# A change to a kernel

A Trainium2 kernel in Tile for eight cores. Each change is traced through the code before it is run; then its result is given, and at the end why.

## The inputs

From the reference program:

~~~python
kernel_name = 'mk_decoder_postln_d1_seqx_r8_0bf160'
~~~

The reference program's inputs, by name, type and shape, before any split over the cores:

~~~text
x: bfloat16 [8, 128, 512]
ctx_4096: bfloat16 [8, 128, 512]
mask_1x1xSxS2_ff0: bfloat16 [1, 1, 128, 128]
L0_xattn_q_proj_w: bfloat16 [4096, 512]
L0_xattn_k_proj_w: bfloat16 [1024, 512]
L0_xattn_v_proj_w: bfloat16 [1024, 512]
L0_xattn_o_proj_w: bfloat16 [512, 4096]
L0_xattn_q_norm_w: bfloat16 [128]
L0_xattn_k_norm_w: bfloat16 [128]
L0_ffn_gate_w: bfloat16 [513, 3]
L0_ffn_gate_b: bfloat16 [3]
L0_ffn_w1: bfloat16 [3, 512, 512]
L0_ffn_b1: bfloat16 [3, 512]
L0_ffn_w2: bfloat16 [3, 512, 512]
L0_ffn_b2: bfloat16 [3, 512]
~~~

## The kernel

This version passes the check below. Lines that stand in the diff are not repeated here, as marked.

~~~python
import numpy as np
import ml_dtypes
import concourse.bass as bass
from concourse import mybir
from concourse.kernels.custom_comms.mesh import (
    tile_mesh_allgather_device,
    tile_mesh_alltoall_device,
)
AX = ("core_a", "core_b", "hbm")
GROUPS = [list(range(8))]
ACT = mybir.ActivationFunctionType
ALU = mybir.AluOpType
X = mybir.AxisListType.X
BF = mybir.dt.bfloat16
F32 = mybir.dt.float32
def input_shard_spec():
    return {
        "x": (None, None, AX),
        "ctx_4096": (AX, None, None),
        "L0_xattn_q_proj_w": (AX, None),
        "L0_xattn_k_proj_w": (AX, None),
        "L0_xattn_v_proj_w": (AX, None),
        "L0_xattn_o_proj_w": (None, AX),
    }
def _constants():
    i = np.arange(128)
    eye = np.eye(128)
    block = np.where((i[:, None] % 16) == (i[None, :] % 16), 0.0, -1e30)
    cb = np.concatenate([eye, 2 * eye, block], axis=1).astype(ml_dtypes.bfloat16)
    ones = np.ones((128, 128))
    row0 = np.zeros((128, 128))
    row0[0] = 1
    vis = int(128 * 0.3)
    tv = np.zeros((128, 2))
    tv[vis:, 0] = 1.0 / ((128 - vis) * 512)
    tv[:vis, 1] = 1.0 / (vis * 512)
    cf = np.concatenate([ones, row0, tv], axis=1).astype(np.float32)
    return cb, cf
def kernel(tc, ins, outs):
    nc = tc.nc
    cb_np, cf_np = _constants()
    cb_dram = nc.inline_tensor(cb_np, name="consts_bf16")
    cf_dram = nc.inline_tensor(cf_np, name="consts_f32")
    x, ctx = ins["x"], ins["ctx_4096"]
    out = outs[0]
    with (
# ... lines 47 to 52 stand in the diff
                inst.ins, point.ins.name,
# ... lines 54 to 61 stand in the diff
        wk = pool.tile([128, 512], BF, name="wk")
        wv = pool.tile([128, 512], BF, name="wv")
        wq = pool.tile([128, 4, 512], BF, name="wq")
        wo = pool.tile([128, 4, 512], BF, name="wo")
        cf = pool.tile([128, 258], F32, name="cf")
        msk = pool.tile([128, 128], BF, name="msk")
        w1 = pool.tile([128, 3, 4, 512], BF, name="w1")
        w2 = pool.tile([128, 3, 4, 512], BF, name="w2")
        nw = pool.tile([128, 2], BF, name="nw")
        b1 = pool.tile([128, 3, 4], BF, name="b1")
        b2 = pool.tile([1, 3 * 512], BF, name="b2")
        gw = pool.tile([128, 4, 3], BF, name="gw")
# ... lines 74 to 132 stand in the diff
        sum1 = pool.tile([128, 4], F32, name="sum1")
# ... lines 134 to 442 stand in the diff
        nc.vector.tensor_scalar(ratio[:], rr[:, 1:2], 1e-8, None, ALU.add)
        nc.vector.reciprocal(ratio[:], ratio[:])
        nc.vector.tensor_tensor(ratio[:], ratio[:], rr[:, 0:1], ALU.mult)
        lg = pool.tile([128, 3], F32, name="lg")
# ... lines 447 to 468 stand in the diff
        nc.vector.tensor_tensor(cc[:, 0:2], p0[:, 1:3], p0[:, 0:2], ALU.is_gt)
        nc.vector.tensor_tensor(cc[:, 2:3], p0[:, 2:3], p0[:, 0:1], ALU.is_gt)
        rk = pool.tile([128, 3], F32, name="rk")
        nc.vector.tensor_tensor(rk[:, 0:1], cc[:, 0:1], cc[:, 2:3], ALU.add)
        nc.vector.scalar_tensor_tensor(rk[:, 1:2], cc[:, 1:2], 1.0, cc[:, 0:1], ALU.add, ALU.subtract)
        nc.vector.scalar_tensor_tensor(rk[:, 2:3], rk[:, 0:1], -1.0, rk[:, 1:2], ALU.mult, ALU.subtract)
        nc.vector.tensor_scalar(rk[:, 2:3], rk[:, 2:3], 3.0, None, ALU.add)
        g1 = pool.tile([128, 3], F32, name="g1")
        nc.vector.tensor_scalar(g1[:], rk[:], 0.0, tw[:, 0:1], ALU.is_equal, ALU.mult)
        g2 = pool.tile([128, 3], F32, name="g2")
# ... lines 479 to 499 stand in the diff
~~~

## The check

Each version is built for the chip and then run in the instruction-level simulator with its race detector on. The run must end, and the outputs must be finite and agree with the reference within bounds. A version can fail by a data race, a semaphore race, a deadlock, NaN or inf, wrong values, a read of memory that it has not written, or a refusal by the build. The simulator fills memory that was never written with NaN and refuses most reads of bytes that still belong to an earlier tile. Tile gives a tile its slot at its first write; tiles of one tag take their slots in the order in which the code first writes them, while other ready work may be reordered; a deadlock over slots is found when the kernel is built.

## Change 1, to the kernel above

~~~diff
--- before.py
+++ after.py
@@ -47,6 +47,11 @@
         tc.sbuf_pool(name="once", bufs=1) as pool,
         tc.sbuf_pool(name="work", bufs=3) as work,
         tc.psum_pool(name="ps", bufs=1) as ps,
+        tc.manual_schedule(
+            engines={
+                mybir.EngineType.PE, mybir.EngineType.Activation, mybir.EngineType.DVE, mybir.EngineType.SP,
+            }
+        ),
     ):
         def after(inst, point):
             tc.add_manual_dep(
@@ -54,8 +59,41 @@
                 mybir.DependencyInfo(mybir.DependencyClass.Sync, mybir.DependencyReason.DATA),
                 reason="spread the loads",
             )
-        def pst(name, dtype=F32, bufs=2, tag=None, shape=(128, 512)):
-            return ps.tile(list(shape), dtype, name=name, tag=tag, bufs=bufs)
+        def pst(name, tag):
+            bufs = {"q": 2, "s": 2, "t": 2, "o": 1, "x": 1, "m": 1}[tag]
+            return ps.tile([128, 512], BF if tag == "t" else F32, name=name, tag=tag, bufs=bufs)
+        def bft(name, tag):
+            if tag == "t":
+                return pst(name, tag)
+            bufs = {"q": 2, "s": 2, "o": 1, "x": 1, "m": 1}[tag]
+            return ps.tile([128, 1024], BF, name=name, tag=tag, bufs=bufs)
+        chain = [None]
+        def pl(inst):
+            if chain[0] is not None:
+                tc.add_manual_dep(
+                    inst.ins, chain[0].name,
+                    mybir.DependencyInfo(mybir.DependencyClass.NoSync, mybir.DependencyReason.DATA),
+                    reason="Pool order",
+                )
+            chain[0] = inst.ins
+            return inst
+        def send(kind, dst, src, stream):
+            def go():
+                if kind == "gather":
+                    tile_mesh_allgather_device(
+                        tc, dst, src, "R p f -> S p R f", replica_groups=GROUPS, stream=stream
+                    )
+                else:
+                    tile_mesh_alltoall_device(tc, dst, src, replica_groups=GROUPS, stream=stream)
+            if chain[0] is None:
+                go()
+            else:
+                with tc.issue_after(chain[0]):
+                    go()
+            for ins in reversed(nc.cur_bb.bb.instructions):
+                if isinstance(ins, mybir.InstRemoteDMABroadcastHostgenTriggerAnt):
+                    chain[0] = ins
+                    break
         cb = pool.tile([128, 384], BF, name="cb")
         xs = pool.tile([128, 8, 64], BF, name="xs")
         cx = pool.tile([128, 512], BF, name="cx")
@@ -74,59 +112,38 @@
         gl = pool.tile([1, 6], BF, name="gl")
         nc.sync.dma_start(out=xs[:], in_=x.rearrange("b c l -> c b l"))
         nc.scalar.dma_start(out=cb[:], in_=cb_dram[:, :])
-        nc.scalar.dma_start(out=cx[:], in_=ctx[0])
-        nc.sync.dma_start(out=wk[:], in_=ins["L0_xattn_k_proj_w"][:, :])
-        nc.sync.dma_start(out=wv[:], in_=ins["L0_xattn_v_proj_w"][:, :])
+        nc.sync.dma_start(out=cx[:], in_=ctx[0])
+        nc.scalar.dma_start(out=wk[:], in_=ins["L0_xattn_k_proj_w"][:, :])
+        nc.scalar.dma_start(out=wv[:], in_=ins["L0_xattn_v_proj_w"][:, :])
         nc.sync.dma_start(
             out=wq[:], in_=ins["L0_xattn_q_proj_w"].rearrange("(h d) i -> d h i", h=4)
         )
-        def late_loads(first, second):
-            after(
-                nc.sync.dma_start(
-                    out=wo[:], in_=ins["L0_xattn_o_proj_w"].rearrange("(a n) j -> n a j", a=4)
-                ),
-                first,
-            )
-            nc.sync.dma_start(out=nw[:, 0:1], in_=ins["L0_xattn_q_norm_w"][:].unsqueeze(1))
-            nc.sync.dma_start(out=nw[:, 1:2], in_=ins["L0_xattn_k_norm_w"][:].unsqueeze(1))
-            nc.sync.dma_start(out=msk[:], in_=ins["mask_1x1xSxS2_ff0"][0, 0])
-        def ffn_loads(point):
-            for dst, src in ((w1, "L0_ffn_w1"), (w2, "L0_ffn_w2")):
-                for e in (0, 2, 1):
-                    after(
-                        nc.sync.dma_start(
-                            out=dst[:, e], in_=ins[src][e].rearrange("(k p) f -> p k f", p=128)
-                        ),
-                        point,
-                    )
-            for dst, src in (
-                (cf[:], cf_dram[:, :]),
-                (b1[:], ins["L0_ffn_b1"].rearrange("e (k p) -> p e k", p=128)),
-                (b2[:], ins["L0_ffn_b2"][:, :].flatten().unsqueeze(0)),
-                (gw[:], ins["L0_ffn_gate_w"][0:512, :].rearrange("(k p) e -> p k e", p=128)),
-                (gl[:, 0:3], ins["L0_ffn_gate_w"][512:513, :]),
-                (gl[:, 3:6], ins["L0_ffn_gate_b"][:].unsqueeze(0)),
-            ):
-                after(nc.sync.dma_start(out=dst, in_=src), point)
+        nc.sync.dma_start(out=nw[:, 0:1], in_=ins["L0_xattn_q_norm_w"][:].unsqueeze(1))
+        nc.sync.dma_start(out=nw[:, 1:2], in_=ins["L0_xattn_k_norm_w"][:].unsqueeze(1))
+        nc.sync.dma_start(out=msk[:], in_=ins["mask_1x1xSxS2_ff0"][0, 0])
+        def load(dst, src_ap, point):
+            after(nc.sync.dma_start(out=dst, in_=src_ap), point)
         ident, ident2, block = cb[:, 0:128], cb[:, 128:256], cb[:, 256:384]
         ones_f, row0_f, tv = cf[:, 0:128], cf[:, 128:256], cf[:, 256:258]
-        epst = pool.tile([128, 1], F32, name="epst")
-        nc.vector.memset(epst[:], 1e-5)
-        mhalf = pool.tile([128, 1], F32, name="mhalf")
-        nc.gpsimd.memset(mhalf[:], -0.5)
+        mhalf = pool.tile([128, 8], F32, name="mhalf")
+        nc.vector.memset(mhalf[:], -0.5)
+        base_e = pool.tile([128, 3], F32, name="base_e")
+        nc.vector.memset(base_e[:], float(np.e))
         ones_row = pool.tile([1, 128], BF, name="ones_row")
         nc.vector.memset(ones_row[:], 1.0)
         ones_col = pool.tile([128, 1], BF, name="ones_col")
         nc.vector.memset(ones_col[:], 1.0)
-        nc.scalar.preload_act_table_set("natural_log_exp_and_others")
-        def rstd_act(dst, src, scale, tmp):
-            nc.scalar.activation(tmp, src, ACT.Ln, bias=epst[:], scale=scale)
-            nc.scalar.activation(dst, tmp, ACT.Exp, scale=-0.5)
+        nc.scalar.preload_act_table_set("exp_and_others")
         xr = pool.tile([128, 4, 8, 16], BF, name="xr")
         nc.vector.tensor_copy(xr[:], xs[:].rearrange("c n (g l) -> c g n l", g=4))
         xrf = xr[:].rearrange("c g n l -> c g (n l)")
         def xg(g):
             return xrf[:, g, :]
+        def transposes(src, name, tag):
+            t = bft(name, tag)
+            for k in range(4):
+                nc.tensor.transpose(t[:, 128 * k : 128 * (k + 1)], src(k), ident)
+            return t[:, 0:512].rearrange("p (k d) -> p k d", k=4)
         sm = pool.tile([128, 4, 128], F32, name="sm")
         nmx = pool.tile([128, 4], F32, name="nmx")
         p1 = pool.tile([128, 4, 128], BF, name="p1")
@@ -134,309 +151,372 @@
         r1 = pool.tile([128, 4], F32, name="r1")
         pn1 = pool.tile([128, 4, 128], BF, name="pn1")
         pt1 = pool.tile([128, 512], BF, name="pt1")
-        xt = pool.tile([128, 512], BF, name="xt")
+        xt = pool.tile([128, 4, 128], BF, name="xt")
         ysend = pool.tile([128, 8, 64], BF, name="ysend")
         grs = []
         for hf in range(2):
-            gr = pst(f"gr{hf}", tag="s", shape=(128, 256))
+            gr = pst(f"gr{hf}", "s")
             for g in (0, 1):
                 nc.tensor.matmul(
                     gr[:, 128 * g : 128 * (g + 1)], xg(2 * hf + g), xg(2 * hf + g), start=True, stop=True
                 )
             grs.append(gr)
+        cxt = pool.tile([128, 4, 128], BF, name="cxt")
+        cx_ps = transposes(lambda k: cx[:, 128 * k : 128 * (k + 1)], "cx_ps", "o")
+        nc.scalar.copy(cxt[:], cx_ps)
+        cxa = pool.tile([128, 8, 512], BF, name="cxa")
+        send("gather", cxa[:], cxt[:].rearrange("p k t -> p (k t)"), "ctx")
+        cxa_v = cxa[:].rearrange("p r (k t) -> p r k t", k=4)
+        xt_ps = transposes(xg, "xt_ps", "t")
         for hf in range(2):
             hs = slice(2 * hf, 2 * hf + 2)
             nc.vector.scalar_tensor_tensor(
-                sm[:, hs, :], grs[hf][:].rearrange("p (g m) -> p g m", g=2), float(1.0 / np.sqrt(128.0)),
-                block.unsqueeze(1).broadcast_to([128, 2, 128]), ALU.mult, ALU.add,
+                sm[:, hs, :], grs[hf][:, 0:256].rearrange("p (g m) -> p g m", g=2),
+                float(1.0 / np.sqrt(128.0)), block.unsqueeze(1).broadcast_to([128, 2, 128]),
+                ALU.mult, ALU.add,
             )
             nc.vector.tensor_reduce(nmx[:, hs], sm[:, hs, :], X, ALU.max, negate=True)
             for g in (2 * hf, 2 * hf + 1):
                 nc.scalar.activation(
                     p1[:, g, :], sm[:, g, :], ACT.Exp, bias=nmx[:, g : g + 1], accum_out=sum1[:, g : g + 1]
                 )
-        xt_ps = pst("xt_ps", BF, tag="t")
-        for g in range(4):
-            nc.tensor.transpose(xt_ps[:, 128 * g : 128 * (g + 1)], xg(g), ident)
-        nc.scalar.copy(xt[:], xt_ps[:])
+        nc.vector.tensor_copy(xt[:], xt_ps)
+        wkv = pool.tile([128, 4, 256], BF, name="wkv")
+        wk_ps = transposes(lambda k: wk[:, 128 * k : 128 * (k + 1)], "wk_ps", "m")
+        wv_ps = transposes(lambda k: wv[:, 128 * k : 128 * (k + 1)], "wv_ps", "o")
+        y_pss, pt_pss = [], []
+        for hf in range(2):
+            y_ps = pst(f"y_ps{hf}", "q")
+            nc.tensor.matmul(
+                y_ps[:, 0:256], ident2, xrf[:, 2 * hf : 2 * hf + 2].rearrange("c g f -> c (g f)"),
+                start=True, stop=False,
+            )
+            y_pss.append(y_ps)
         for hf in range(2):
             hs = slice(2 * hf, 2 * hf + 2)
-            cs = slice(256 * hf, 256 * (hf + 1))
-            y_ps = pst(f"y_ps{hf}", tag="q", shape=(128, 256))
-            nc.tensor.matmul(
-                y_ps[:], ident2, xrf[:, hs].rearrange("c g f -> c (g f)"), start=True, stop=False
-            )
             nc.vector.reciprocal(r1[:, hs], sum1[:, hs])
-            pt_ps = pst(f"pt_ps{hf}", BF, tag="t", shape=(128, 256))
             for g in (2 * hf, 2 * hf + 1):
                 nc.vector.tensor_scalar(pn1[:, g, :], p1[:, g, :], r1[:, g : g + 1], None, ALU.mult)
+        nc.scalar.copy(wkv[:, :, 0:128], wk_ps)
+        for hf in range(2):
+            pt_ps = bft(f"pt_ps{hf}", "t")
+            for g in (2 * hf, 2 * hf + 1):
                 nc.tensor.transpose(pt_ps[:, 128 * (g % 2) : 128 * (g % 2 + 1)], pn1[:, g, :], ident)
-            nc.vector.tensor_copy(pt1[:, cs], pt_ps[:])
+            nc.vector.tensor_copy(pt1[:, 256 * hf : 256 * (hf + 1)], pt_ps[:, 0:256])
+        for hf in range(2):
             for g in (2 * hf, 2 * hf + 1):
-                sl = slice(128 * (g % 2), 128 * (g % 2 + 1))
                 gs = slice(128 * g, 128 * (g + 1))
-                nc.tensor.matmul(y_ps[:, sl], xt[:, gs], pt1[:, gs], start=False, stop=(g % 2 == 1))
-            y_out = ysend[:].rearrange("c n (g l) -> c g n l", g=4)[:, hs]
-            y_in = y_ps[:].rearrange("c (g n l) -> c g n l", g=2, n=8)
+                nc.tensor.matmul(
+                    y_pss[hf][:, 128 * (g % 2) : 128 * (g % 2 + 1)], xt[:, g, :], pt1[:, gs],
+                    start=False, stop=(g % 2 == 1),
+                )
+            y_out = ysend[:].rearrange("c n (g l) -> c g n l", g=4)[:, 2 * hf : 2 * hf + 2]
+            y_in = y_pss[hf][:, 0:256].rearrange("c (g n l) -> c g n l", g=2, n=8)
             if hf:
-                nc.vector.tensor_copy(y_out, y_in)
+                y_done = nc.vector.tensor_copy(y_out, y_in)
             else:
                 nc.scalar.copy(y_out, y_in)
+        nc.scalar.copy(wkv[:, :, 128:256], wv_ps)
         yr = pool.tile([128, 8, 64], BF, name="yr")
-        tile_mesh_alltoall_device(tc, yr[:], ysend[:], replica_groups=GROUPS, stream="y")
-        def transpose4(src, dst, name, eng):
-            t = pst(name, BF, tag="t")
-            for k in range(4):
-                nc.tensor.transpose(t[:, 128 * k : 128 * (k + 1)], src(k), ident)
-            if eng == "act":
-                return nc.scalar.copy(dst, t[:].rearrange("p (k d) -> p k d", k=4))
-            return nc.vector.tensor_copy(dst, t[:].rearrange("p (k d) -> p k d", k=4))
-        cxt = pool.tile([128, 4, 128], BF, name="cxt")
-        cx_done = transpose4(lambda k: cx[:, 128 * k : 128 * (k + 1)], cxt[:], "cx_ps", "dve")
-        late_loads(cx_done, cx_done)
-        cxa = pool.tile([128, 8, 512], BF, name="cxa")
-        tile_mesh_allgather_device(
-            tc, cxa[:], cxt[:].rearrange("p k t -> p (k t)"), "R p f -> S p R f",
-            replica_groups=GROUPS, stream="ctx",
-        )
-        cxa_v = cxa[:].rearrange("p r (k t) -> p r k t", k=4)
-        wkv = pool.tile([128, 4, 256], BF, name="wkv")
-        transpose4(lambda k: wk[:, 128 * k : 128 * (k + 1)], wkv[:, :, 0:128], "wk_ps", "act")
-        transpose4(lambda k: wv[:, 128 * k : 128 * (k + 1)], wkv[:, :, 128:256], "wv_ps", "dve")
-        wqm = pool.tile([128, 4], F32, name="wqm")
-        wqc = pool.tile([128, 4, 512], BF, name="wqc")
-        for h in range(4):
-            junkw = work.tile([128, 512], BF, name="junkw")
-            nc.scalar.activation(
-                junkw[:], wq[:, h, :], ACT.Copy, scale=1.0 / 512, accum_out=wqm[:, h : h + 1]
-            )
-            nc.vector.tensor_scalar(wqc[:, h, :], wq[:, h, :], wqm[:, h : h + 1], None, ALU.subtract)
+        send("a2a", yr[:], ysend[:], "y")
+        load(wo[:], ins["L0_xattn_o_proj_w"].rearrange("(a n) j -> n a j", a=4), y_done)
+        nwf = pool.tile([128, 1], F32, name="nwf")
+        nc.vector.tensor_scalar(nwf[:], nw[:, 0:1], float(1.0 / np.sqrt(128.0)), None, ALU.mult)
+        nc.vector.tensor_tensor(nwf[:], nwf[:], nw[:, 1:2], ALU.mult)
         wqt = pool.tile([128, 4, 4, 128], BF, name="wqt")
         for h in range(4):
-            transpose4(
-                lambda k, h=h: wqc[:, h, 128 * k : 128 * (k + 1)], wqt[:, h], f"wq_ps{h}",
-                "act" if h % 2 else "dve",
-            )
-        wot = pool.tile([128, 4, 4, 128], BF, name="wot")
-        for h in range(4):
-            transpose4(
-                lambda k, h=h: wo[:, k, 128 * h : 128 * (h + 1)], wot[:, h], f"wo_ps{h}",
-                "act" if h % 2 else "dve",
-            )
+            t = transposes(lambda k, h=h: wq[:, h, 128 * k : 128 * (k + 1)], f"wq_ps{h}", "t" if h % 2 else "m")
+            if h % 2:
+                nc.scalar.copy(wqt[:, h], t)
+            else:
+                nc.vector.tensor_copy(wqt[:, h], t)
         kv = pool.tile([128, 8, 256], BF, name="kv")
-        for bp in range(4):
-            kp = pst(f"kv_ps{bp}", tag="q")
+        ksq = pool.tile([128, 8], F32, name="ksq")
+        krs = pool.tile([128, 8], F32, name="krs")
+        kn = pool.tile([128, 8, 128], BF, name="kn")
+        kt = pool.tile([128, 8, 128], BF, name="kt")
+        def kv_proj(bp):
+            kp = pst(f"kv_ps{bp}", "q" if bp < 2 else "s")
             for j in range(2):
                 for k in range(4):
                     nc.tensor.matmul(
                         kp[:, 256 * j : 256 * (j + 1)], cxa_v[:, 2 * bp + j, k, :], wkv[:, k, :],
                         start=(k == 0), stop=(k == 3),
                     )
-            dst = kv[:, 2 * bp : 2 * bp + 2, :].rearrange("p b f -> p (b f)")
-            if bp % 2:
-                nc.scalar.copy(dst, kp[:])
-            else:
-                nc.vector.tensor_copy(dst, kp[:])
-        ksq = pool.tile([128, 8], F32, name="ksq")
-        for b in range(8):
-            junk = work.tile([128, 128], BF, name="junk")
-            nc.scalar.activation(junk[:], kv[:, b, 0:128], ACT.Square, accum_out=ksq[:, b : b + 1])
-        kln = pool.tile([128, 8], F32, name="kln")
-        krs = pool.tile([128, 8], F32, name="krs")
-        rstd_act(krs[:], ksq[:], 1.0 / 128, kln[:])
-        nwf = pool.tile([128, 1], F32, name="nwf")
-        nc.vector.tensor_scalar(
-            nwf[:], nw[:, 0:1], float(1.0 / np.sqrt(128.0)), None, ALU.mult
-        )
-        nc.vector.tensor_tensor(nwf[:], nwf[:], nw[:, 1:2], ALU.mult)
-        kn = pool.tile([128, 8, 128], BF, name="kn")
-        kt = pool.tile([128, 8, 128], BF, name="kt")
-        for b in range(8):
-            nc.vector.tensor_scalar(kn[:, b, :], kv[:, b, 0:128], krs[:, b : b + 1], None, ALU.mult)
-        for q in range(2):
-            t = pst(f"kt_ps{q}", BF, tag="t")
+            nc.scalar.copy(kv[:, 2 * bp : 2 * bp + 2, :].rearrange("p b f -> p (b f)"), kp[:])
+        def k_squares(bp):
+            for b in (2 * bp, 2 * bp + 1):
+                junk = work.tile([128, 128], BF, name="junk")
+                nc.vector.scalar_tensor_tensor(
+                    junk[:], kv[:, b, 0:128], 1.0 / 128, kv[:, b, 0:128], ALU.mult, ALU.mult,
+                    accum_out=ksq[:, b : b + 1],
+                )
+        def k_scale(q):
+            c4 = slice(4 * q, 4 * q + 4)
+            nc.vector.tensor_scalar(ksq[:, c4], ksq[:, c4], 1e-5, None, ALU.add)
+            pl(nc.gpsimd.tensor_tensor(krs[:, c4], ksq[:, c4], mhalf[:, 0:4], ALU.pow))
+            for b in range(4 * q, 4 * q + 4):
+                if b % 2:
+                    nc.scalar.activation(kn[:, b, :], kv[:, b, 0:128], ACT.Copy, scale=krs[:, b : b + 1])
+                else:
+                    nc.vector.tensor_scalar(kn[:, b, :], kv[:, b, 0:128], krs[:, b : b + 1], None, ALU.mult)
+        def k_transpose(q):
+            t = bft(f"kt_ps{q}", "t")
             for j in range(4):
                 nc.tensor.transpose(t[:, 128 * j : 128 * (j + 1)], kn[:, 4 * q + j, :], ident)
             nc.vector.tensor_scalar(
-                kt[:, 4 * q : 4 * q + 4, :].rearrange("p b t -> p (b t)"), t[:], nwf[:], None, ALU.mult
-            )
+                kt[:, 4 * q : 4 * q + 4, :].rearrange("p b t -> p (b t)"), t[:, 0:512], nwf[:], None, ALU.mult
+            )
+        wot = pool.tile([128, 4, 4, 128], BF, name="wot")
+        def wo_transpose(h):
+            t = transposes(lambda k: wo[:, k, 128 * h : 128 * (h + 1)], f"wo_ps{h}", "o" if h % 2 else "m")
+            if h % 2:
+                nc.scalar.copy(wot[:, h], t)
+            else:
+                nc.vector.tensor_copy(wot[:, h], t)
         def stats(src, name):
             st = pool.tile([128, 6], F32, name=name + "_st")
             nc.vector.bn_stats(st[:], src)
             mv = pool.tile([128, 2], F32, name=name + "_mv")
             nc.vector.bn_aggr(mv[:], st[:])
             return mv
+        def rstd(mv, name):
+            ve = pool.tile([128, 1], F32, name=name + "_ve")
+            rs = pool.tile([128, 1], F32, name=name + "_rs")
+            nc.vector.tensor_scalar(ve[:], mv[:, 1:2], 1e-5, None, ALU.add)
+            pl(nc.gpsimd.tensor_tensor(rs[:], ve[:], mhalf[:, 0:1], ALU.pow))
+            return rs
+        kv_proj(0)
         yrf = yr[:].rearrange("p r l -> p (r l)")
+        mv1 = stats(yrf, "ln1")
+        yc = pool.tile([128, 512], BF, name="yc")
+        nc.vector.tensor_scalar(yc[:], yrf, mv1[:, 0:1], None, ALU.subtract)
         yt = pool.tile([128, 4, 128], BF, name="yt")
-        transpose4(lambda k: yrf[:, 128 * k : 128 * (k + 1)], yt[:], "x1_ps", "dve")
-        ya = pool.tile([128, 8, 512], BF, name="ya")
-        tile_mesh_allgather_device(
-            tc, ya[:], yt[:].rearrange("p k t -> p (k t)"), "R p f -> S p R f",
-            replica_groups=GROUPS, stream="x1",
-        )
-        ya_v = ya[:].rearrange("p r (k t) -> p r k t", k=4)
-        mv1 = stats(yrf, "ln1")
-        va = pool.tile([128, 8, 1], F32, name="va")
+        yt_ps = transposes(lambda k: yc[:, 128 * k : 128 * (k + 1)], "yt_ps", "t")
+        yt_done = nc.vector.tensor_copy(yt[:], yt_ps)
         ev1 = pool.tile([128, 1], F32, name="ev1")
         nc.vector.tensor_scalar(ev1[:], mv1[:, 1:2], 1e-5, 1e-5, ALU.add, ALU.mult)
-        tile_mesh_allgather_device(
-            tc, va[:], ev1[:], "R p f -> S p R f", replica_groups=GROUPS, stream="var"
-        )
-        ln1 = pool.tile([128, 1], F32, name="ln1")
-        rs1 = pool.tile([128, 1], F32, name="rs1")
-        rstd_act(rs1[:], mv1[:, 1:2], 1.0, ln1[:])
+        ya = pool.tile([128, 8, 512], BF, name="ya")
+        send("gather", ya[:], yt[:].rearrange("p k t -> p (k t)"), "x1")
+        ya_v = ya[:].rearrange("p r (k t) -> p r k t", k=4)
+        va = pool.tile([128, 8, 1], F32, name="va")
+        send("gather", va[:], ev1[:], "var")
+        rs1 = rstd(mv1, "ln1")
+        kv_proj(1)
+        k_squares(0)
+        kv_proj(2)
+        k_squares(1)
+        k_scale(0)
+        wo_transpose(0)
+        wo_transpose(1)
+        kv_proj(3)
+        k_transpose(0)
+        wo_transpose(2)
+        k_squares(2)
+        wo_transpose(3)
+        k_squares(3)
+        k_scale(1)
+        woa = []
+        for h in range(4):
+            w = pool.tile([128, 8, 512], BF, name=f"woa{h}")
+            send("gather", w[:], wot[:, h].rearrange("p k n -> p (k n)"), f"wo{h}")
+            woa.append(w)
         x1f = pool.tile([128, 512], F32, name="x1f")
+        x1h = pool.tile([128, 512], BF, name="x1h")
+        x1l = pool.tile([128, 512], BF, name="x1l")
         nc.vector.tensor_scalar(x1f[:], yrf, mv1[:, 0:1], rs1[:], ALU.subtract, ALU.mult)
-        woa = []
-        for hp in range(2):
-            w = pool.tile([128, 8, 1024], BF, name=f"woa{hp}")
-            tile_mesh_allgather_device(
-                tc, w[:], wot[:, 2 * hp : 2 * hp + 2].rearrange("p h k n -> p (h k n)"),
-                "R p f -> S p R f", replica_groups=GROUPS, stream=f"wo{hp}",
-            )
-            woa.append(w[:].rearrange("p r (h n) -> p r h n", h=2))
-        xo = pst("xo", tag="x", bufs=1)
-        n_o = 0
-        for hp in range(2):
-            qt = pool.tile([128, 2, 8, 128], BF, name=f"qt{hp}")
-            q2 = pool.tile([128, 2, 8, 128], BF, name=f"q2{hp}")
-            for th in range(2):
-                for j in range(2):
-                    qp = pst(f"q_ps{hp}{th}{j}", tag="q")
-                    for k in range(4):
-                        nc.tensor.matmul(
-                            qp[:], wqt[:, 2 * hp + j, k, :], ya_v[:, 4 * th : 4 * th + 4, k, :],
-                            start=(k == 0), stop=(k == 3),
-                        )
-                    sl = slice(4 * th, 4 * th + 4)
-                    nc.vector.tensor_copy(qt[:, j, sl, :].rearrange("p b t -> p (b t)"), qp[:])
-                    qf = qt[:, j, sl, :].rearrange("p b t -> p (b t)")
-                    nc.gpsimd.tensor_tensor(
-                        q2[:, j, sl, :].rearrange("p b t -> p (b t)"), qf, qf, ALU.mult
-                    )
-            qs = pst(f"qs{hp}", tag="t", shape=(128, 16))
-            for b in range(8):
-                for j in range(2):
-                    c = 2 * b + j
-                    nc.tensor.matmul(qs[:, c : c + 1], q2[:, j, b, :], ones_col[:], start=True, stop=True)
-            qln = pool.tile([128, 16], F32, name=f"qln{hp}")
-            qrs = pool.tile([128, 16], F32, name=f"qrs{hp}")
-            qms = pool.tile([128, 16], F32, name=f"qms{hp}")
+        nc.vector.tensor_copy(x1h[:], x1f[:])
+        nc.vector.tensor_tensor(x1l[:], x1f[:], x1h[:], ALU.subtract)
+        xo = pst("xo", "x")
+        qts, q2s, sps, rqs, pes, smes, pns, pts = {}, {}, {}, {}, {}, {}, {}, {}
+        ots, oas = {}, {}
+        def u_q(u):
+            h, th = divmod(u, 2)
+            qp = pst(f"q_ps{u}", "q")
+            for k in range(4):
+                nc.tensor.matmul(
+                    qp[:], wqt[:, h, k, :], ya_v[:, 4 * th : 4 * th + 4, k, :], start=(k == 0), stop=(k == 3)
+                )
+            qt = work.tile([128, 512], BF, name="qt", bufs=4)
+            q2 = work.tile([128, 512], BF, name="q2", bufs=3)
+            nc.scalar.copy(qt[:], qp[:])
+            pl(nc.gpsimd.tensor_tensor(q2[:], qt[:], qt[:], ALU.mult))
+            qts[u], q2s[u] = qt, q2
+        def u_sumsq(u):
+            th = u % 2
+            qs = pst(f"qs{u}", "m")
+            for i in range(4):
+                nc.tensor.matmul(
+                    qs[:, i : i + 1], q2s[u][:, 128 * i : 128 * (i + 1)], ones_col[:], start=True, stop=True
+                )
+            qms = work.tile([128, 4], F32, name="qms")
             nc.vector.scalar_tensor_tensor(
-                qms[:].rearrange("p (b j) -> p b j", j=2), qs[:].rearrange("p (b j) -> p b j", j=2),
-                1.0 / 128, va[:].broadcast_to([128, 8, 2]), ALU.mult, ALU.add,
-            )
-            qrr = pool.tile([128, 16], F32, name=f"qrr{hp}")
-            nc.scalar.activation(qln[:], qms[:], ACT.Ln)
-            nc.scalar.activation(qrr[:], qln[:], ACT.Exp, scale=0.5)
-            nc.scalar.activation(qrs[:], qln[:], ACT.Exp, scale=-0.5)
-            ot = pool.tile([128, 8, 256], BF, name=f"ot{hp}")
-            for bp in range(4):
-                sp = pst(f"s_ps{hp}{bp}", tag="s")
-                for i in range(4):
-                    b, j = 2 * bp + i // 2, i % 2
-                    c = 4 * bp + i
-                    dg = work.tile([128, 128], BF, name="dg", bufs=6)
-                    nc.gpsimd.tensor_scalar(dg[:], ident, qrr[:, c : c + 1], None, ALU.mult)
-                    reg = sp[:, 128 * i : 128 * (i + 1)]
-                    nc.tensor.matmul(reg, qt[:, j, b, :], kt[:, b, :], start=True, stop=False)
-                    nc.tensor.matmul(reg, dg[:], msk[:], start=False, stop=True)
-                nm = work.tile([128, 4], F32, name="nm")
-                nc.vector.tensor_reduce(
-                    nm[:], sp[:].rearrange("p (i k) -> p i k", i=4), X, ALU.max, negate=True
-                )
-                nb = work.tile([128, 4], F32, name="nb")
-                nc.vector.tensor_tensor(nb[:], nm[:], qrs[:, 4 * bp : 4 * bp + 4], ALU.mult)
-                pe = work.tile([128, 4, 128], BF, name="pe")
-                sme = work.tile([128, 4], F32, name="sme")
-                for i in range(4):
-                    c = 4 * bp + i
-                    nc.scalar.activation(
-                        pe[:, i, :], sp[:, 128 * i : 128 * (i + 1)], ACT.Exp, bias=nb[:, i : i + 1],
-                        scale=qrs[:, c : c + 1], accum_out=sme[:, i : i + 1],
-                    )
-                rse = work.tile([128, 4], F32, name="rse")
-                nc.vector.reciprocal(rse[:], sme[:])
-                pn = work.tile([128, 4, 128], BF, name="pn")
-                for i in range(4):
-                    nc.vector.tensor_scalar(pn[:, i, :], pe[:, i, :], rse[:, i : i + 1], None, ALU.mult)
-                tp = pst(f"p_ps{hp}{bp}", BF, tag="t")
-                for i in range(4):
-                    nc.tensor.transpose(tp[:, 128 * i : 128 * (i + 1)], pn[:, i, :], ident)
-                pt = work.tile([128, 512], BF, name="pt")
-                nc.vector.tensor_copy(pt[:], tp[:])
-                op = pst(f"o_ps{hp}{bp}", tag="o", bufs=1)
-                for i in range(2):
-                    nc.tensor.matmul(
-                        op[:, 256 * i : 256 * (i + 1)], kv[:, 2 * bp + i, 128:256],
-                        pt[:, 256 * i : 256 * (i + 1)], start=True, stop=True,
-                    )
-                o_done = nc.scalar.copy(ot[:, 2 * bp : 2 * bp + 2, :].rearrange("p b f -> p (b f)"), op[:])
-                if (hp, bp) == (0, 2):
-                    ffn_loads(o_done)
-            oa = pool.tile([128, 8, 256], BF, name=f"oa{hp}")
-            tile_mesh_alltoall_device(tc, oa[:], ot[:], replica_groups=GROUPS, stream=f"o{hp}")
-            for r in range(8):
-                for j in range(2):
-                    nc.tensor.matmul(
-                        xo[:], oa[:, r, 128 * j : 128 * (j + 1)], woa[hp][:, r, j, :],
-                        start=(n_o == 0), stop=(n_o == 31),
-                    )
-                    n_o += 1
-        y2 = pool.tile([128, 512], F32, name="y2")
-        nc.vector.tensor_tensor(y2[:], xo[:], x1f[:], ALU.add)
-        mv2 = stats(y2[:], "ln2")
-        ln2 = pool.tile([128, 1], F32, name="ln2")
-        rs2 = pool.tile([128, 1], F32, name="rs2")
-        rstd_act(rs2[:], mv2[:, 1:2], 1.0, ln2[:])
-        x2b = pool.tile([128, 512], BF, name="x2b")
-        nc.vector.tensor_scalar(x2b[:], y2[:], mv2[:, 0:1], rs2[:], ALU.subtract, ALU.mult)
-        x2t = pool.tile([128, 4, 128], BF, name="x2t")
-        transpose4(lambda k: x2b[:, 128 * k : 128 * (k + 1)], x2t[:], "x2_ps", "dve")
-        x2f = pool.tile([128, 512], F32, name="x2f")
-        nc.vector.tensor_scalar(x2f[:], y2[:], mv2[:, 0:1], rs2[:], ALU.subtract, ALU.mult)
+                qms[:], qs[:, 0:4], 1.0 / 128, va[:, 4 * th : 4 * th + 4, 0], ALU.mult, ALU.add
+            )
+            rq = work.tile([128, 4], F32, name="rq")
+            pl(nc.gpsimd.tensor_tensor(rq[:], qms[:], mhalf[:, 0:4], ALU.pow))
+            rqs[u] = rq
+        def u_scores(u):
+            th = u % 2
+            sp = pst(f"s_ps{u}", "s")
+            for i in range(4):
+                nc.tensor.matmul(
+                    sp[:, 128 * i : 128 * (i + 1)], qts[u][:, 128 * i : 128 * (i + 1)], kt[:, 4 * th + i, :],
+                    start=True, stop=True,
+                )
+            sps[u] = sp
+        def u_softmax(u):
+            sl = work.tile([128, 4, 128], F32, name="sl", bufs=2)
+            for i in range(4):
+                nc.vector.scalar_tensor_tensor(
+                    sl[:, i, :], sps[u][:, 128 * i : 128 * (i + 1)], rqs[u][:, i : i + 1], msk[:],
+                    ALU.mult, ALU.add,
+                )
+            nm = work.tile([128, 4], F32, name="nm")
+            nc.vector.tensor_reduce(nm[:], sl[:], X, ALU.max, negate=True)
+            pe = work.tile([128, 4, 128], BF, name="pe")
+            sme = work.tile([128, 4], F32, name="sme")
+            for i in range(4):
+                nc.scalar.activation(
+                    pe[:, i, :], sl[:, i, :], ACT.Exp, bias=nm[:, i : i + 1], accum_out=sme[:, i : i + 1]
+                )
+            pes[u], smes[u] = pe, sme
+        def u_norm(u):
+            rse = work.tile([128, 4], F32, name="rse")
+            nc.vector.reciprocal(rse[:], smes[u][:])
+            pn = work.tile([128, 4, 128], BF, name="pn")
+            for i in range(4):
+                nc.vector.tensor_scalar(pn[:, i, :], pes[u][:, i, :], rse[:, i : i + 1], None, ALU.mult)
+            pns[u] = pn
+        def u_transpose(u):
+            tp = bft(f"p_ps{u}", "t")
+            for i in range(4):
+                nc.tensor.transpose(tp[:, 128 * i : 128 * (i + 1)], pns[u][:, i, :], ident)
+            pt = work.tile([128, 512], BF, name="pt")
+            nc.vector.tensor_copy(pt[:], tp[:, 0:512])
+            pts[u] = pt
+        def u_av(u):
+            h, th = divmod(u, 2)
+            if th == 0:
+                ots[h] = pool.tile([128, 8, 128], BF, name=f"ot{h}")
+            op = pst(f"o_ps{u}", "o")
+            for i in range(4):
+                nc.tensor.matmul(
+                    op[:, 128 * i : 128 * (i + 1)], kv[:, 4 * th + i, 128:256],
+                    pts[u][:, 128 * i : 128 * (i + 1)], start=True, stop=True,
+                )
+            done = nc.scalar.copy(
+                ots[h][:, 4 * th : 4 * th + 4, :].rearrange("p b t -> p (b t)"), op[:]
+            )
+            if th == 1:
+                oas[h] = pool.tile([128, 8, 128], BF, name=f"oa{h}")
+                send("a2a", oas[h][:], ots[h][:], f"o{h}")
+            return done
+        def o_proj(h, lo, hi):
+            for r in range(lo, hi):
+                nc.tensor.matmul(
+                    xo[:], oas[h][:, r, :], woa[h][:, r, :], start=False, stop=(h == 3 and r == 7)
+                )
+        u_q(0)
+        k_transpose(1)
+        u_q(1)
+        nc.tensor.matmul(xo[:], ident, x1h[:], start=True, stop=False)
+        nc.tensor.matmul(xo[:], ident, x1l[:], start=False, stop=False)
+        u_sumsq(0)
+        filler = {5: [(0, 0, 4)], 6: [(0, 4, 8)], 7: [(1, 0, 4)], 8: [(1, 4, 8)]}
+        ffn_loads = {
+            3: [(w1, "L0_ffn_w1", 2), (w1, "L0_ffn_w1", 0)],
+            4: [(w1, "L0_ffn_w1", 1), (w2, "L0_ffn_w2", 2)],
+            5: [(w2, "L0_ffn_w2", 0), (w2, "L0_ffn_w2", 1)],
+        }
+        for s in range(9):
+            if s + 1 < 8:
+                u_sumsq(s + 1)
+            if s < 8:
+                u_scores(s)
+            if s + 2 < 8:
+                u_q(s + 2)
+            if s < 8:
+                u_softmax(s)
+            for f in filler.get(s, ()):
+                o_proj(*f)
+            if s >= 1:
+                u_norm(s - 1)
+                u_transpose(s - 1)
+                done = u_av(s - 1)
+                for dst, src_name, e in ffn_loads.get(s, ()):
+                    load(dst[:, e], ins[src_name][e].rearrange("(k p) f -> p k f", p=128), done)
+                if s == 3:
+                    load(cf[:], cf_dram[:, :], done)
+                    load(b1[:], ins["L0_ffn_b1"].rearrange("e (k p) -> p e k", p=128), done)
+                    load(b2[:], ins["L0_ffn_b2"][:, :].flatten().unsqueeze(0), done)
+                    load(gw[:], ins["L0_ffn_gate_w"][0:512, :].rearrange("(k p) e -> p k e", p=128), done)
+                    load(gl[:, 0:3], ins["L0_ffn_gate_w"][512:513, :], done)
+                    load(gl[:, 3:6], ins["L0_ffn_gate_b"][:].unsqueeze(0), done)
+        nc.scalar.preload_act_table_set("gelu_and_others")
+        o_proj(2, 0, 8)
         b1f = pool.tile([128, 3, 4], F32, name="b1f")
         nc.vector.tensor_copy(b1f[:], b1[:])
         b1h = pool.tile([128, 4], F32, name="b1h")
         nc.vector.tensor_scalar(b1h[:], b1[:, 2, :], 0.5, None, ALU.mult)
-        ye = {}
-        for e in (0, 2, 1):
-            hps = pst(f"h_ps{e}", tag="q")
+        gp = pool.tile([128, 8], F32, name="gp")
+        nc.vector.memset(gp[:], -1.0)
+        o_proj(3, 0, 8)
+        yes = {}
+        for e, tag in ((2, "s"), (0, "s"), (1, "m")):
+            yes[e] = pst(f"ye_ps{e}", tag)
+            nc.tensor.matmul(
+                yes[e][:], ones_row[:], b2[:, 512 * e : 512 * (e + 1)], start=True, stop=False
+            )
+        mv2 = stats(xo[:], "ln2")
+        rs2 = rstd(mv2, "ln2")
+        x2b = pool.tile([128, 512], BF, name="x2b")
+        x2t = pool.tile([128, 4, 128], BF, name="x2t")
+        nc.vector.tensor_scalar(x2b[:], xo[:], mv2[:, 0:1], rs2[:], ALU.subtract, ALU.mult)
+        x2_ps = transposes(lambda k: x2b[:, 128 * k : 128 * (k + 1)], "x2_ps", "t")
+        nc.vector.tensor_copy(x2t[:], x2_ps)
+        x2f = pool.tile([128, 512], F32, name="x2f")
+        nc.vector.tensor_scalar(x2f[:], xo[:], mv2[:, 0:1], rs2[:], ALU.subtract, ALU.mult)
+        ra = pool.tile([128, 1], F32, name="ra")
+        nc.vector.tensor_reduce(ra[:], x2f[:], X, ALU.add, apply_absolute_value=True)
+        tvr = pool.tile([128, 2], F32, name="tvr")
+        nc.vector.tensor_scalar(tvr[:], tv, ra[:], None, ALU.mult)
+        hps = {}
+        def expert_in(e, tag):
+            hps[e] = pst(f"h_ps{e}", tag)
             for f in range(4):
                 for k in range(4):
                     nc.tensor.matmul(
-                        hps[:, 128 * f : 128 * (f + 1)], w1[:, e, k, 128 * f : 128 * (f + 1)], x2t[:, k, :],
-                        start=(k == 0), stop=(k == 3),
+                        hps[e][:, 128 * f : 128 * (f + 1)], w1[:, e, k, 128 * f : 128 * (f + 1)],
+                        x2t[:, k, :], start=(k == 0), stop=(k == 3),
                     )
-            at = pool.tile([128, 4, 128], BF, name=f"at{e}")
+        ats = {e: pool.tile([128, 4, 128], BF, name=f"at{e}") for e in range(3)}
+        def expert_act(e):
             for f in range(4):
-                hsl = hps[:, 128 * f : 128 * (f + 1)]
+                hsl = hps[e][:, 128 * f : 128 * (f + 1)]
+                at = ats[e][:, f, :]
                 if e == 0:
-                    nc.scalar.activation(at[:, f, :], hsl, ACT.Tanh, bias=b1f[:, 0, f : f + 1])
+                    nc.scalar.activation(at, hsl, ACT.Tanh, bias=b1f[:, 0, f : f + 1])
                 elif e == 1:
-                    nc.scalar.activation(at[:, f, :], hsl, ACT.Gelu, bias=b1f[:, 1, f : f + 1])
+                    nc.scalar.activation(at, hsl, ACT.Gelu, bias=b1f[:, 1, f : f + 1])
                 else:
                     th = work.tile([128, 128], F32, name="th")
                     nc.scalar.activation(th[:], hsl, ACT.Tanh, bias=b1h[:, f : f + 1], scale=0.5)
                     hb = work.tile([128, 128], F32, name="hb")
-                    nc.vector.tensor_scalar(
-                        hb[:], hsl, b1f[:, 2, f : f + 1], 0.5, ALU.add, ALU.mult
-                    )
-                    nc.vector.scalar_tensor_tensor(at[:, f, :], th[:], 1.0, hb[:], ALU.add, ALU.mult)
-            yp = pst(f"y_ps{e}", tag="s" if e != 1 else "o", bufs=2 if e != 1 else 1)
-            nc.tensor.matmul(yp[:], ones_row[:], b2[:, 512 * e : 512 * (e + 1)], start=True, stop=False)
+                    nc.vector.tensor_scalar(hb[:], hsl, b1f[:, 2, f : f + 1], 0.5, ALU.add, ALU.mult)
+                    nc.vector.scalar_tensor_tensor(at, th[:], 1.0, hb[:], ALU.add, ALU.mult)
+        def expert_out(e):
             for f in range(4):
-                nc.tensor.matmul(yp[:], at[:, f, :], w2[:, e, f, :], start=False, stop=(f == 3))
-            ye[e] = yp
-        ra = pool.tile([128, 1], F32, name="ra")
-        nc.vector.tensor_reduce(ra[:], x2f[:], X, ALU.add, apply_absolute_value=True)
-        tvr = pool.tile([128, 2], F32, name="tvr")
-        nc.vector.tensor_scalar(tvr[:], tv, ra[:], None, ALU.mult)
-        rp = pst("r_ps", tag="t", shape=(128, 16))
-        nc.tensor.matmul(rp[:, 0:2], ones_f, tvr[:], start=True, stop=True)
+                nc.tensor.matmul(yes[e][:], ats[e][:, f, :], w2[:, e, f, :], start=False, stop=(f == 3))
+        expert_in(2, "q")
+        rp = pst("r_ps", "o")
         for k in range(4):
             nc.tensor.matmul(rp[:, 2:5], x2t[:, k, :], gw[:, k, :], start=(k == 0), stop=(k == 3))
         nc.tensor.matmul(rp[:, 5:11], ones_row[:], gl[:], start=True, stop=True)
+        nc.tensor.matmul(rp[:, 0:2], ones_f, tvr[:], start=True, stop=True)
+        expert_act(2)
+        expert_in(0, "q")
+        expert_act(0)
         rr = pool.tile([128, 16], F32, name="rr")
         nc.vector.tensor_copy(rr[:, 0:11], rp[:, 0:11])
         ratio = pool.tile([128, 1], F32, name="ratio")
@@ -447,22 +527,26 @@
         nc.vector.scalar_tensor_tensor(lg[:], rr[:, 5:8], ratio[:], rr[:, 8:11], ALU.mult, ALU.add)
         nc.vector.tensor_tensor(lg[:], lg[:], rr[:, 2:5], ALU.add)
         lmx = pool.tile([128, 1], F32, name="lmx")
-        nc.vector.tensor_reduce(lmx[:], lg[:], X, ALU.max, negate=True)
-        gp = pool.tile([128, 8], F32, name="gp")
-        nc.vector.memset(gp[:], -1.0)
+        nc.vector.tensor_reduce(lmx[:], lg[:], X, ALU.max)
+        nc.vector.tensor_scalar(lg[:], lg[:], lmx[:], None, ALU.subtract)
+        pl(nc.gpsimd.tensor_tensor(gp[:, 0:3], base_e[:], lg[:], ALU.pow))
+        expert_in(1, "q")
+        expert_act(1)
+        expert_out(2)
         gsum = pool.tile([128, 1], F32, name="gsum")
-        nc.scalar.activation(gp[:, 0:3], lg[:], ACT.Exp, bias=lmx[:], accum_out=gsum[:])
+        nc.vector.tensor_reduce(gsum[:], gp[:, 0:3], X, ALU.add)
         nc.vector.reciprocal(gsum[:], gsum[:])
         nc.vector.tensor_scalar(gp[:, 0:3], gp[:, 0:3], gsum[:], None, ALU.mult)
         top = pool.tile([128, 8], F32, name="top")
         nc.vector.max(top[:], gp[:])
+        p0_ps = pst("p0_ps", "o")
+        nc.tensor.matmul(p0_ps[:, 0:4], row0_f, gp[:, 0:4], start=True, stop=True)
+        expert_out(0)
         den = pool.tile([128, 1], F32, name="den")
         nc.vector.scalar_tensor_tensor(den[:], top[:, 0:1], 1e-8, top[:, 1:2], ALU.add, ALU.add)
         nc.vector.reciprocal(den[:], den[:])
         tw = pool.tile([128, 2], F32, name="tw")
         nc.vector.tensor_scalar(tw[:], top[:, 0:2], den[:], None, ALU.mult)
-        p0_ps = pst("p0_ps", tag="t", shape=(128, 16))
-        nc.tensor.matmul(p0_ps[:, 0:4], row0_f, gp[:, 0:4], start=True, stop=True)
         p0 = pool.tile([128, 4], F32, name="p0")
         nc.vector.tensor_copy(p0[:], p0_ps[:, 0:4])
         cc = pool.tile([128, 3], F32, name="cc")
@@ -479,21 +563,20 @@
         nc.vector.tensor_scalar(g2[:], rk[:], 1.0, tw[:, 1:2], ALU.is_equal, ALU.mult)
         gg = pool.tile([128, 3], F32, name="gg")
         nc.vector.tensor_tensor(gg[:], g1[:], g2[:], ALU.add)
+        expert_out(1)
         acc = x2f
-        for e in (0, 2, 1):
+        for e in (2, 0, 1):
             nxt = pool.tile([128, 512], F32, name=f"acc{e}")
-            nc.vector.scalar_tensor_tensor(nxt[:], ye[e][:], gg[:, e : e + 1], acc[:], ALU.mult, ALU.add)
+            nc.vector.scalar_tensor_tensor(nxt[:], yes[e][:], gg[:, e : e + 1], acc[:], ALU.mult, ALU.add)
             acc = nxt
         mv3 = stats(acc[:], "ln3")
-        ve3 = pool.tile([128, 1], F32, name="ve3")
-        rs3 = pool.tile([128, 1], F32, name="rs3")
-        nc.vector.tensor_scalar(ve3[:], mv3[:, 1:2], 1e-5, None, ALU.add)
-        nc.gpsimd.tensor_tensor(rs3[:], ve3[:], mhalf[:], ALU.pow)
-        res = pool.tile([128, 512], BF, name="res")
-        nc.vector.tensor_scalar(res[:], acc[:], mv3[:, 0:1], rs3[:], ALU.subtract, ALU.mult)
-        alls = pool.tile([128, 8, 512], BF, name="alls")
-        tile_mesh_allgather_device(
-            tc, alls[:], res[:], "R p f -> S p R f", replica_groups=GROUPS, stream="out"
-        )
-        nc.sync.dma_start(out=out[0:4].rearrange("b c l -> c b l"), in_=alls[:, 0:4, :])
-        nc.scalar.dma_start(out=out[4:8].rearrange("b c l -> c b l"), in_=alls[:, 4:8, :])
+        rs3 = rstd(mv3, "ln3")
+        for hf in range(2):
+            res = pool.tile([128, 256], BF, name=f"res{hf}")
+            cs = slice(256 * hf, 256 * (hf + 1))
+            nc.vector.tensor_scalar(res[:], acc[:, cs], mv3[:, 0:1], rs3[:], ALU.subtract, ALU.mult)
+            alls = pool.tile([128, 8, 256], BF, name=f"alls{hf}")
+            send("gather", alls[:], res[:], f"out{hf}")
+            (nc.scalar if hf else nc.sync).dma_start(
+                out=out[:, :, cs].rearrange("b c l -> c b l"), in_=alls[:]
+            )
~~~

### Trace

1. Hunks, in order.
 - `tc.manual_schedule` covers PE, Activation, DVE and SP.
 - `pst` and `bft` use PSUM tags q2, s2, t2, o1, x1, m1.
 - `pl` chains Pool work; `send` puts the mesh helpers on that chain.
 - Loads are re-queued: `cx` on SP, `wk` and `wv` on ACT. `mhalf` becomes [128,8], and `base_e` is new.
 - Front end: `grs`, `cx_ps`, `xt_ps`, `wk_ps`, `wv_ps`, `y_pss`, `pt_ps`.
 - LN1 sends `yc`, the centred `y`, and `wqc` goes.
 - `kv_proj`, `k_squares`, `k_scale` and `k_transpose` replace the K block. `woa` becomes four gathers.
 - Eight attention units replace the two head pairs. `xo` is seeded by `x1h` and `x1l`.
 - FFN: `yes` is seeded with the bias, the gate uses Pool pow, and the output goes in two halves.

2. PSUM space. The passing code had s2, t2, q2, x1, o1: eight slots. The new code has nine. In bytes, `[128, 512], BF if tag == "t"` is 1,024 and every other slot is 2,048: 4,096 + 4,096 + 2,048 + 2,048·3 = 16,384, exactly the 16 KiB per partition. Rounding each slot to a bank would give 18,432, which does not fit. So the size passes only if the two `t` tiles share a bank. The sizing is consistent with that: every other BF tile is widened to 1,024 elements, and all users of `t` are transposes. The allocator's lines are not printed, so this stays open as the main build risk.

3. If `t` is shared, does accumulation break? The Trainium skill's PSUM page says a short-element transpose overwrites and clears the bank's bits. No accumulating matmul uses `t` now (`qs` moved to `m`, `r_ps` and `p0_ps` to `o`), so no partial sum is lost. A second question is `pt_ps1` being written by PE while DVE copies `pt_ps0`. The same page counts that as a collision in one bank and quadrant. Dependency tracking by bank would order the two; no printed line does. This is a second conditional risk.

4. Front end by hand. PE order is gr0, gr1 (s), cx (o), xt (t), wk (m), wv (o), y0, y1 (q), pt0, pt1 (t). `wv_ps` needs the ACT copy of `cx_ps`, traced before it. `pt_ps1` takes `xt_ps`'s slot, and `nc.vector.tensor_copy(xt[:], xt_ps)` precedes the softmax normalisation on DVE. ACT runs the cxt copy, four Exps, the wk copy, y0's copy, then the wv copy; none waits on a later ACT instruction. No cycle.

5. Does `start=True` clear something live? Each `y_ps` opens 256 columns with `ident2` and then adds two 128-column halves with `start=False`. The two groups sit in different q slots. Correct.

6. LN1 and Q. Subtracting the mean from `y` equals centring the rows of `wq`. Q lacks the factor rs1, so the mean square needs 1e-5·(var+1e-5): `ev1` is exactly that. `va[:, 4*th : 4*th + 4, 0]` gives [128,4], matching `qs[:, 0:4]`. The old code added mask/rq before scaling by rq; the new form `sp * rq + msk` is the same.

7. K. `(kv/128)*kv` summed into `ksq` gives the mean square, 1e-5 is added, and Pool raises it to -0.5. `k_squares(0)` and `(1)` precede `k_scale(0)`, covering batches 0 to 3; `(2)` and `(3)` precede `k_scale(1)`. `kt` is complete once `k_transpose(1)` runs, before `u_scores(0)`. The Pool operands are SBUF, so the ban on PSUM there is met.

8. Pool order: ctx, y, x1, var, rs1, krs, krs, wo0 to wo3, q2(0), q2(1), rq(0), and so on. krs needs only ctx, and wo needs the load behind `y_done`. On DVE, `x1f` waits for rs1, which is earlier on Pool. Every core sends in the same order, and no printed send waits on a later one. The helper's inside is not printed.

9. Loop slots.
 - s=0: `u_sumsq(1)` takes m after qms(0), scores(0) takes s, `u_q(2)` takes q.
 - s=4: `u_q(6)` reuses qt slot 2, whose last reader scores(2) is long issued; rq(5) reuses rq(2), read by softmax(2). Scores(4) needs softmax(2) finished.
 - s=8: norm, transpose and av of unit 7.
 
 The single `o` slot is freed by each ACT copy before the next `u_av`.

10. `o_proj` timing. `oas[0]` is created at s=2 and first read at s=5; `oas[1]` at s=4, read at s=7; `oas[2]` at s=6 and `oas[3]` at s=8, both read after the loop. The groups are 8·4 = 32 matmuls after the two seeds, with stop at h=3, r=7. `x1h + x1l` carries the residual to nearly fp32. `xo` is opened before the first filler.

11. Tail. ye2 and ye0 take both s slots, freed by softmax(6) and (7); ye1 takes m after qms(7). h_ps2 and h_ps0 use q, and h_ps1 waits for Tanh and `hb` on h_ps2, traced earlier. `r_ps` takes o after unit 7's copy; `p0_ps` takes it after `rr`. `th` has three buffers for four trips, freed by the DVE product. `rp` columns 2:5 finish accumulating before the later `start=True` matmuls. No cycle.

12. Gate. `lg - max` is at most 0, and e to that power equals the old Exp. `gp` is filled with -1 before the pow writes 0:3. `gsum` reduces those three. Experts keep index e in `gg[:, e:e+1]`; only the order of addition changes. Each DVE instruction has at most one PSUM tensor input.

13. Output. `alls` [128,8,256] holds rank r in axis 1, matching batch, and `cs` selects the columns. Both halves are written. In SBUF, the removed `wqc`, `junkw` and pooled qt/q2 outweigh `sl`, `qt` and `q2`; no growth of note.

14. Weighing. Data flow, slot orders and arithmetic all close. What remains is the ninth PSUM slot: a refusal if `t` is rounded to whole banks, or a bank conflict if it is shared without ordering. The byte total meets the limit exactly and `t` is confined to transposes, so sharing looks workable. The riskiest new access is the `t` pair, closed on size by the 1,024-byte shape in `pst`. The forecast is a pass, with refusal next likeliest.

Verdict before the run: it passes the check (chance of passing: 62 in 100).

### Result

The version was refused by the build.

~~~text
ValueError: Not enough space for pool "ps" with 18 kb per partition, max_allocated=0 in MemoryType.PSUM. There was 8 banks left
Pool allocated at kernel.py:57
~~~

## Trying a fix

Step 2 found this: its 18,432 bytes, nine slots rounded to banks, are the message's 18 kb for pool "ps", against 8 banks left. The ninth slot must go. One `t` slot serves because every printed `t` tile's copy is traced before the next `t` tile's first transpose.

~~~diff
--- before.py
+++ after.py
@@ -61,5 +61,5 @@
             )
         def pst(name, tag):
-            bufs = {"q": 2, "s": 2, "t": 2, "o": 1, "x": 1, "m": 1}[tag]
+            bufs = {"q": 2, "s": 2, "t": 1, "o": 1, "x": 1, "m": 1}[tag]
             return ps.tile([128, 512], BF if tag == "t" else F32, name=name, tag=tag, bufs=bufs)
         def bft(name, tag):
~~~

The slots become q2, s2, t1, o1, x1, m1: eight banks, 16 KiB, which fits. Every `t` tile now waits for the preceding one's reader; `xt_ps` is copied before `pt_ps0`, and the others are copied at once, so no cycle opens. SBUF stays well under its limit by count. The remaining risk is a fault in the Pool chain or the mesh sends that the refusal hid. Chance of passing: 77 in 100.

The patched version passed the check.

The run confirms that eight slots fit and that one `t` slot closes no cycle; the patched version was not run on a chip. The patch cures the fault. It gives up double buffering in `t`: `pt_ps1`'s transposes now wait for the copy of `pt_ps0`. Lowering `q` instead would not do, since both `y_ps` tiles are opened before either is read. The forecast's "by count" for SBUF shows no count.

## Why change 1 failed

The deciding rule, each PSUM tile of up to 2 KiB per partition padded to one whole bank, is Tile's, and the refusal bears it out. The Trainium skill's PSUM page gives the other side, eight banks of 2 KiB per partition. Before the change these lines were protected by having eight slots, s, t and q doubled and x and o single. The added tag `m` made the ninth.

On a chip. The build refuses this version, so no program exists and nothing reaches a chip.

The trace in hindsight. Step 2 went wrong in its weighing. It computed both totals, then left the matter open, and step 14 leaned towards sharing because "The byte total meets the limit exactly". Two live tiles cannot share a bank, so the printed tag table was enough to decide the case.

Step 14 also calls the `t` pair "closed on size by the 1,024-byte shape in `pst`", which is false, since each of the two takes a whole bank. Step 2's sum by contents is right, and so is its "eight slots" for the passing code.

Step 3's collision question cannot arise in the failing version, which is never built. In the patched version the one `t` slot makes each tile's transposes wait for the reader of the tile before.

To carry over. When a change adds a PSUM tag or raises `bufs` in a Tile kernel, count slots as whole banks against eight, because a tile smaller than 2 KiB per partition still takes a full bank.
